# A change to a kernel

A Trainium2 kernel in raw Bass. Each change is traced through the code before it is run; then its result is given, and at the end why.

## The inputs

From the reference program:

~~~python
kernel_name = 'mk_gnn_resnorm_d1_gnn_r64_a62aba'
_drawn_inputs = setup_inputs
def setup_inputs(seed: int=0):
    np.random.seed(seed)
    _w = jnp.asarray
    def _rec_inputs():
        import jax
        import jax.numpy as jnp
        _gk = jax.random.key(seed)
        x = -0.0003713 + 1 * jax.random.normal(jax.random.fold_in(_gk, 1), (100000, 128), jnp.float32)
        src = jax.random.randint(jax.random.fold_in(_gk, 2), (50000,), 0, 100000, jnp.int32)
        dst = jnp.minimum((100000 * jax.random.uniform(jax.random.fold_in(_gk, 3), (50000,)) ** 2.0).astype(jnp.int32), 99999)
        _o = jnp.argsort(dst, stable=True)
        src = src[_o]
        dst = dst[_o]
        edge_attr_64 = 0.000155561 + 1.00019 * jax.random.normal(jax.random.fold_in(_gk, 11), (50000, 64), jnp.float32)
        return (x, src, dst, edge_attr_64)
    x, src, dst, edge_attr_64 = _rec_inputs()
    def _L0_gnn_setup():
        import jax, jax.numpy as jnp
        import numpy as np
        N, E, D, ED = (100000, 9375, 128, 64)
        RMS_EPS = 1.1920929e-07
        DEG_POWER = 0.5
        key = jax.random.key(seed)
        ks = jax.random.split(key, 12)
        s = 0.05
        return {'x': jax.random.normal(ks[0], (N, D), jnp.float32), 'edge_index': jax.random.randint(ks[1], (2, E), 0, N, jnp.int32), 'edge_attr': jax.random.normal(ks[2], (E, ED), jnp.float32), 'W1n': jax.random.normal(ks[3], (D, D), jnp.float32) * s, 'b1n': jnp.zeros((D,), jnp.float32), 'W2n': jax.random.normal(ks[4], (D, D), jnp.float32) * s, 'b2n': jnp.zeros((D,), jnp.float32), 'W1e': jax.random.normal(ks[5], (ED, D), jnp.float32) * s, 'b1e': jnp.zeros((D,), jnp.float32), 'W2e': jax.random.normal(ks[6], (D, D), jnp.float32) * s, 'b2e': jnp.zeros((D,), jnp.float32), 'gin_eps': jnp.float32(0.0), 'rms_w': jnp.ones((D,), jnp.float32)}
    _L0_gnn_all = _L0_gnn_setup()
    _L0_gnn_in = {k: v for k, v in _L0_gnn_all.items() if k in ('W1n', 'b1n', 'W2n', 'b2n', 'W1e', 'b1e', 'W2e', 'b2e', 'gin_eps', 'rms_w')}
    del _L0_gnn_all
    return {'x': x, 'src': src, 'dst': dst, 'edge_attr_64': edge_attr_64, 'L0_gnn_W1n': _L0_gnn_in['W1n'], 'L0_gnn_b1n': _L0_gnn_in['b1n'], 'L0_gnn_W2n': _L0_gnn_in['W2n'], 'L0_gnn_b2n': _L0_gnn_in['b2n'], 'L0_gnn_W1e': _L0_gnn_in['W1e'], 'L0_gnn_b1e': _L0_gnn_in['b1e'], 'L0_gnn_W2e': _L0_gnn_in['W2e'], 'L0_gnn_b2e': _L0_gnn_in['b2e'], 'L0_gnn_gin_eps': _L0_gnn_in['gin_eps'], 'L0_gnn_rms_w': _L0_gnn_in['rms_w']}
def setup_inputs(seed=0):
    import zlib
    import numpy as np
    out = dict(_drawn_inputs(seed))
    spreads = {'L0_gnn_b1n': (0.0, 0.413),
     'L0_gnn_b2n': (0.0, 0.1),
     'L0_gnn_b1e': (0.0, 2.0),
     'L0_gnn_b2e': (0.0, 2.0),
     'L0_gnn_rms_w': (1.0, 0.2)}
    factors = {'edge_attr_64': 6.833, 'L0_gnn_W1e': 6.826, 'L0_gnn_W2e': 5.415}
    for name, (base, spread) in spreads.items():
        noise = np.random.default_rng([zlib.crc32(name.encode()), seed]).standard_normal(out[name].shape)
        drawn = base * np.exp(spread * noise) if base else spread * noise
        out[name] = jnp.asarray(drawn.astype(out[name].dtype))
    for name, factor in factors.items():
        out[name] = (out[name] * factor).astype(out[name].dtype)
    return out
~~~

## The kernel

This version passes the check below. Parts that the changes do not touch are left out, as marked.

~~~python
import concourse.bass as bass
from concourse import mybir
from contextlib import ExitStack
class Count:
    def __init__(self, i, per, base, first=1, last=2):
        self.i, self.per, self.base, self.first, self.last = i, per, base, first, last
    def __add__(self, k):
        return Count(self.i, self.per, self.base + k, self.first, self.last)
    def __sub__(self, k):
        return Count(self.i, self.per, self.base - k, self.first, self.last)
    def __mul__(self, k):
        return Count(self.i, self.per * k, self.base * k, self.first, self.last)
# ... lines 13 to 21 left out
def build(nc, x, src, dst, edge_attr, W1n, b1n, W2n, b2n, W1e, b1e, W2e, b2e, gin_eps, rms_w, out):
    f32 = mybir.dt.float32
    bf16 = mybir.dt.bfloat16
    f16 = mybir.dt.float16
    i32 = mybir.dt.int32
    ALU = mybir.AluOpType
    ACT = mybir.ActivationFunctionType
    P = 128
    N, D = x.shape
    E, ED = edge_attr.shape
    RMS_EPS = 1.1920929e-07
    EPS_FLOOR = 1e-12
    LN_EPS = 1e-05
    TB = 4
    W = TB * P
    G = 7
    T = -(-E // (P * G * 2 * TB)) * G * 2 * TB
    TG = T // G
    SEG = P * TG
    BATCHES = T // TB
    GB = TG // TB
# ... lines 43 to 54 left out
    assert TG % CHUNK == 0 and T % CHUNK == 0
    DR = 4
    JOIN_STEP = 5
    JOIN_AT = 8
# ... lines 59 to 66 stand in the diff
    HIGHS = -(-N // KEYS)
# ... lines 68 to 74 stand in the diff
    BN = 16
    SPB = BN // TB
    BROWS = BN * P
    BLOCKS = -(-N // BROWS)
    LASTC = (N - (BLOCKS - 1) * BROWS) // P
    assert 0 < LASTC < BN and NREM
# ... lines 81 to 92 left out
    with ExitStack() as ctx:
        def sb(name, shape, dt=f32):
            return ctx.enter_context(nc.sbuf_tensor(name, shape, dt))
        def sem(name):
            return ctx.enter_context(nc.semaphore(name))
        def sems(name, n):
            return [sem(f"{name}{i}") for i in range(n)]
        ident = sb("ident", [P, P])
        iota_i = sb("iota_i", [P, HIGH], i32)
        iota_h = sb("iota_h", [P, HIGH], f16)
        key_i = sb("key_i", [P, KCH], i32)
        key_no = sb("key_no", [P, KCH])
        iota_x = sb("iota_x", [P, COLS], f16)
# ... lines 106 to 108 left out
        w1n = sb("w1n", [D, D])
# ... lines 110 to 113 left out
        eps1 = sb("eps1", [P, 1])
        eps_abs = sb("eps_abs", [P, 1])
        eps_sign = sb("eps_sign", [P, 1])
        eps_inv = sb("eps_inv", [P, 1])
        rms_eps = sb("rms_eps", [P, 1])
        ln_eps = sb("ln_eps", [P, 1])
        bias_r = sb("bias_r", [3, 2, D])
        bias_p = sb("bias_p", [3, 3, 2, D], bf16)
        bias = sb("bias", [P, 2, TB, D], bf16)
        sca_i = sb("sca_i", [P, T], i32)
        fin_i = sb("fin_i", [P, G], i32)
        same = sb("same", [P, G, P])
        joined = sb("joined", [P, G, D])
        thr_i = sb("thr_i", [1, BLOCKS], i32)
        counting = ctx.enter_context(ExitStack())
        def sb(name, shape, dt=f32):
            return counting.enter_context(nc.sbuf_tensor(name, shape, dt))
        hi_i = sb("hi_i", [P, T], i32)
# ... lines 132 to 139 stand in the diff
            return listing.enter_context(nc.sbuf_tensor(name, shape, dt))
        temps = [sb(name, [P, T]) for name in ("gidx", "far", "sca_f", "eqn", "new", "fst", "start", "left", "keep")]
        gidx, far, sca_f, eqn, new, fst, start, left, keep = temps
        listing.close()
        def sb(name, shape, dt=f32):
            return ctx.enter_context(nc.sbuf_tensor(name, shape, dt))
        staged = sb("staged", [P, STAGES, CHUNK, D])
        persistent, early = ctx, ctx.enter_context(ExitStack())
        def sb(name, shape, dt=f32):
            return early.enter_context(nc.sbuf_tensor(name, shape, dt))
        xs = sb("xs", [P, XS, TB, D])
        zeros = sb("zeros", [P, BN, D])
# ... lines 152 to 157 stand in the diff
        high_b = sb("high_b", [BATCHES, W], f16)
        low_m = sb("low_m", [P, P])
        up_m = sb("up_m", [P, P])
        segs = sb("segs", [P, 6, G])
        fin_no_i = sb("fin_no_i", [P, 1], i32)
        fin_no = sb("fin_no", [P, 1])
        flags = sb("flags", [P, 2, G])
        fin_f = sb("fin_f", [P, G])
        block_i = sb("block_i", [1, BLOCKS], i32)
        block_f = sb("block_f", [1, BLOCKS])
        thr_f = sb("thr_f", [1, BLOCKS])
        tops_i = sb("tops_i", [1, G - 1], i32)
        tops_f = sb("tops_f", [1, G - 1])
        src_x = sb("src_x", [P, T], i32)
        src_top = sb("src_top", [P, T])
        cont = sb("cont", [P, T])
        length = sb("length", [P, T])
        deg = sb("deg", [P, DR, TB])
        root = sb("root", [P, 2, TB])
        ds = sb("ds", [P, 2, TB])
# ... lines 178 to 191 stand in the diff
        cand_i = sb("cand_i", [P, CANDS], i32)
        cand_part_i = sb("cand_part_i", [P, 2, CANDS], i32)
        cand_key = sb("cand_key", [P, CANDS])
        cand_new = sb("cand_new", [P, CANDS])
        cand_own = sb("cand_own", [P, CANDS])
        cand_len = sb("cand_len", [P, CANDS])
        cand_len_i = sb("cand_len_i", [P, CANDS], i32)
        cand_low_i = sb("cand_low_i", [P, CANDS], i32)
        summing.close()
        def sb(name, shape, dt=f32):
            return early.enter_context(nc.sbuf_tensor(name, shape, dt))
# ... lines 203 to 209 left out
        def sb(name, shape, dt=f32):
            return persistent.enter_context(nc.sbuf_tensor(name, shape, dt))
# ... lines 212 to 233 left out
        ps = [ctx.enter_context(nc.psum_tensor(f"bank{i}", [P, 512], f32)) for i in range(8)]
# ... lines 235 to 238 left out
        dst_in = sem("dst_in")
        tops_in = sem("tops_in")
        thr_ready = sem("thr_ready")
        ea_padded = sem("ea_padded")
        wts_in = sem("wts_in")
        bias_in = sem("bias_in")
        consts = sem("consts")
# ... lines 246 to 248 left out
        dchain = sem("dchain")
        bias_ready = sem("bias_ready")
        iota_set = sem("iota_set")
        dst_set = sem("dst_set")
        dst_cols = sem("dst_cols")
        src_parts = sem("src_parts")
        src_cols = sem("src_cols")
        high_turned = sem("high_turned")
        high_ready = sem("high_ready")
        high_out = sem("high_out")
        high_hot = sem("high_hot")
        steps_ready = sem("steps_ready")
        counted = sem("counted")
        cnt_ready = sem("cnt_ready")
        cnt_turned = sem("cnt_turned")
        digits_ready = sem("digits_ready")
        cand_in = sem("cand_in")
        cand_found = sem("cand_found")
        cand_summed = sem("cand_summed")
        ends_ready = sem("ends_ready")
        ends_turned = sem("ends_turned")
        eps_ready = sem("eps_ready")
        lists_ready = sem("lists_ready")
# ... lines 272 to 329 left out
        def at(n):
            return n.value() if isinstance(n, Count) else n
        def need(eng, s, value):
            if isinstance(value, Count):
                assert value.per * value.first + value.base > 0
            if not (isinstance(value, int) and value <= 0):
                eng.wait_ge(s, at(value))
        def apart(eng, passed):
            eng.sem_inc(passed, 1)
        def run(eng, total, unroll, step, tail=0, peel=0):
            rounds = total // unroll - peel
            for n in range(unroll):
                step(n, n % unroll)
            with eng.Fori(1, rounds) as i:
                for u in range(unroll):
                    step(Count(i, unroll, u, 1, rounds), u)
            for n in range(rounds * unroll, total + tail):
                step(n, n % unroll)
        def run_nodes(eng, step, tail, begin=0):
# ... lines 349 to 386 left out
        ZERO_DMAS = ZERO_TILES + 2
        WEIGHTS = 8
        COUNTS = ((0, 1), (6, 7))
# ... lines 390 to 396 stand in the diff
            return 1 if q * 2 >= GB else 3 if pair_rows(q) else 2
        def ea_loaded(b):
            q = b // 2
            return 16 * sum(ea_dmas(k) for k in range(q % ER, q + 1, ER))
        ag_zero = agg_d[0:NPP * P, :].rearrange("(p i) d -> p i d", p=P)
        def block_rows(t, B):
            lo, w = (N - BROWS * (B + 1), BN) if B < BLOCKS - 1 else (NREM, LASTC)
# ... lines 404 to 410 left out
        def _(sp):
            def src_rows(lo, hi, s, n, landed):
                sp.dma_start(src_x[lo:hi, s * TG:s * TG + n],
                             bass.AP(src.tensor, (G - 1 - s) * SEG + lo * TG, [[TG, hi - lo], [1, n]])).then_inc(landed, 16)
# ... lines 415 to 640 left out
        def _(act):
            def dst_rows(lo, hi, s, first, n):
                act.dma_start(dst_x[lo:hi, s, first:first + n],
                              bass.AP(dst.tensor, (G - 1 - s) * SEG + lo * TG + first - 1, [[TG, hi - lo], [1, n]])
                              ).then_inc(dst_in, 16)
# ... lines 646 to 652 left out
            act.wait_ge(consts, 4)
            act.activation(iota_h[:, :], iota_i[:, :], ACT.Copy).then_inc(iota_set, 1)
            act.wait_ge(src_parts, 1)
            act.activation(src_key[:, :], src_key_i[:, :], ACT.Copy).then_inc(src_cols, 1)
# ... lines 657 to 673 stand in the diff
                act.activation(eaT[:, u % 2, :], ps[2][0:ED, :], ACT.Copy).then_inc(eaT_ready, 1)
            def edge_step(b):
                m, r = b - 3, (b - 3) % 2
                if 0 <= m < BATCHES:
                    act.wait_ge(root_ready, m + 1)
                    need(act, weighed, m - 1)
                    act.activation(ds[:, r, :], root[:, r, :], ACT.Copy, scale=eps_inv[:, 0:1]).then_inc(ds_ready, 1)
                if b < BATCHES:
                    act.wait_ge(h_done, b + 1)
                    need(act, m_done, b - 1)
                    act.activation(he[:, b % 2, :], ps[3][:, :], ACT.Relu, bias=b1e_c[:, 0:1]).then_inc(h_ready, 1)
# ... lines 685 to 713 left out
            def node_step(n, u):
# ... lines 715 to 745 left out
                for m, w in scaled_steps(n, u, 20, 16):
                    v, B, o, h = w % ZR, m // SPB, (w // SPB) % OR, (w % SPB) * TB
                    share = 3 if solo(m) else 1 if not isinstance(B, int) or B < SPLIT else 2 if B < BLOCKS - 2 else 1 if B < BLOCKS - 1 else 2 if m < STEPS - 1 else 0
                    act.wait_ge(offset_ready, at(B + 1))
                    if h == 0:
                        need(act, out_sent[o], B // OR * 16)
                    for j in range(TB - share, TB):
                        last = act.activation(on[:, o, h + j, :], z[:, v, j, :], ACT.Identity,
                                              bias=offset[:, v // SPB, h + j:h + j + 1],
# ... lines 755 to 761 left out
        def _(dve):
            done = [0]
            def link(ins):
                done[0] += 1
                ins.then_inc(dchain, 1)
                dve.wait_ge(dchain, done[0])
            dve.memset(dst_x[:, :, :], NO_NODE).then_inc(dst_padded, 1)
            dve.memset(zeros[:, :, :], 0.0).then_inc(zero_set, 1)
            dve.memset(ea[ROWS:P, :, :, :], 0.0).then_inc(ea_padded, 1)
            dve.memset(rms_eps[:, :], RMS_EPS)
            link(dve.memset(ln_eps[:, :], LN_EPS * RMS_EPS))
# ... lines 773 to 781 stand in the diff
            dve.tensor_scalar(src_key_i[:, :], src_x[:, :], KEYS - 1, None, ALU.bitwise_and)
# ... lines 783 to 815 stand in the diff
                dve.wait_ge(highq_in[0], 16)
                for c in range(KCH):
# ... lines 818 to 929 stand in the diff
                    need(dve, root_ready, b - DR + 1)
                if j == TB // 2:
                    dve.wait_ge(second_counted, b + 1)
                return dve.scalar_tensor_tensor(picked[:, j, :], iota_x[:, :], src_top[:, b * TB + j:b * TB + j + 1],
                                                count_bank(b, j), ALU.is_equal, ALU.mult,
                                                accum_out=deg[:, b % DR, j:j + 1])
            def floor_degrees(b):
                dve.wait_ge(deg_picked, b + 1)
                dve.scalar_tensor_tensor(deg[:, b % DR, :], deg[:, b % DR, :], 1.0, length[:, b * TB:(b + 1) * TB],
                                         ALU.max, ALU.mult).then_inc(deg_floored, 1)
            def invert_degrees(b):
                dve.wait_ge(deg_floored, b + 1)
                dve.reciprocal(deg[:, b % DR, :], deg[:, b % DR, :]).then_inc(deg_ready, 1)
            def sum_tile(b, j):
# ... lines 944 to 951 left out
                dve.scalar_tensor_tensor(sums[:, q, k, :], sums[:, (q - (k == 0)) % SUMP, (k - 1) % (2 * TB), :],
                                         cont[:, t:t + 1], weights[:, b % 2, j, :],
                                         ALU.mult, ALU.add).then_inc(summed, 1)
# ... lines 955 to 1020 left out
            def node_step(n, u):
# ... lines 1022 to 1085 left out
                if live(m, STEPS) and solo(m):
                    B, o, h = m // SPB, (v // SPB) % OR, (v % SPB) * TB
                    if h == 0:
                        dve.wait_ge(rstd_ready, at(B + 1))
                        need(dve, out_sent[o], B // OR * 16)
                    dve.tensor_scalar(on[:, o, h, :], z[:, v, 0, :], neg_mean[:, v // SPB, h:h + 1],
                                      rstd[:, v // SPB, h:h + 1], ALU.add, ALU.mult).then_inc(fin_ready, 1)
# ... lines 1093 to 1106 left out
        def _(pe):
            pe.wait_ge(ident_s, 1)
            pe.wait_ge(src_cols, 1)
            for j in range(TB):
# ... lines 1111 to 1131 stand in the diff
                need(pe, deg_picked if half else first_picked, b - 1)
                for tile in range(half * TB // 2, (half + 1) * TB // 2):
                    for c in range(KCH):
                        last = pe.matmul(count_bank(b, tile), picks[:, s, c, tile * P:(tile + 1) * P], digits[:, c, :],
                                         start=c == 0, stop=c == KCH - 1)
                last.then_inc(second_counted if half else first_counted, 1)
# ... lines 1138 to 1143 left out
            def edge_step(b, u):
                s, r = u % 2, (u - 1) % 2
                if live(b, BATCHES):
                    pe.wait_ge(eaT_ready, at(b + 1))
                    need(pe, h_ready, b)
                    need(pe, joined_ready, (b - 1 - JOIN_STEP) // GB)
                    pe.matmul(ps[3][:, :], w1e[:, :], eaT[:, s, :], start=True, stop=True).then_inc(h_done, 1)
# ... lines 1151 to 1154 left out
                if live(b - 1, BATCHES):
# ... lines 1156 to 1158 left out
                    pe.wait_ge(h_ready, at(b))
# ... lines 1160 to 1165 left out
                if live(b, BATCHES):
                    pick_counts(b, s, 1)
            def join_tails(s, b):
                q, k = ((s + 1) * TG - 1) // (2 * TB) % SUMP, ((s + 1) * TG - 1) % (2 * TB)
                pe.wait_ge(summed, (s + 1) * TG)
# ... lines 1171 to 1184 stand in the diff
            pe.wait_ge(digits_ready, 1)
            turn_inputs(0, 0)
            for b in range(BATCHES + JOIN_STEP + 1):
                edge_step(b, b)
            pe.wait_ge(msg_ready, BATCHES)
            pe.wait_ge(deg_picked, BATCHES)
            pe.wait_ge(joined_ready, G)
            def node_step(n, u):
                m, s = n - 4, (u - 4) % 2
                if live(m, STEPS):
# ... lines 1195 to 1197 left out
                    pe.wait_ge(hn_ready, at(m + 1))
# ... lines 1199 to 1203 left out
                if live(m, STEPS):
                    B, xsl, asl, h = place(m, u - 1)
                    pe.wait_ge(xn_in[xsl], at(block_loads(B, XR)))
# ... lines 1207 to 1242 left out
~~~

## The check

Each version is built for the chip and then run in the instruction-level simulator with its race detector on. The run must end, and the outputs must be finite and agree with the reference within bounds. A version can fail by a data race, a semaphore race, a deadlock, NaN or inf, wrong values, a read of memory that it has not written, or a refusal by the build. The simulator fills memory that was never written with NaN and refuses most reads of bytes that still belong to an earlier tile. The race detector takes semaphore waits and drains, with what follows from them, as order. Queue order serves between TensorE's matmuls and transposes, except in the row-tile case below; on another engine it does not order a compute instruction's write after an earlier compute instruction's read, whatever the distance. It also counts as data races, when nothing orders them, two engines on one PSUM bank and 32-partition quadrant, reads included; two matmuls from different row tiles of one tiling mode into one bank and quadrant; and two Pool instructions in which different Q7 cores both read or both write the same 16 partitions, the cores being counted from each operand's start partition. A wait on an engine's compute instruction covers its earlier compute instructions. Most reads of SBUF or PSUM bytes last written under another tensor's name are refused, padding included.

## Change 1, to the kernel above

~~~diff
--- before.py
+++ after.py
@@ -59,8 +59,11 @@
     ROWS = FULL_P // 32 * 32
     SKIP = 1000000.0
     BIG = 65536.0
-    HIGH = -(-N // P)
+    LOW = 2 * P
+    HIGH = -(-N // LOW)
     HIGH += HIGH % 2
+    CS = 4
+    LISTS_AT, TURN_AT, JOINS_AT, OPS = 3, 36, 42, 2
     CHUNK_BITS = 2
     KCH = 1 << CHUNK_BITS
     KEYS = KCH * P
@@ -68,7 +71,7 @@
     DIGIT = 2048
     CANDS = -(-E // DIGIT)
     COLS = HIGHS + CANDS
-    assert COLS <= W // 2 and HIGH <= HIGHS * KCH and DIGIT * CANDS < 65504
+    assert COLS <= W // 2 and 2 * HIGH <= HIGHS * KCH and HIGH <= W and DIGIT * CANDS < 65504
     assert E < 65504 and (N + P) * 2 < 2 ** 24
     NPP = N // P
     NREM = N - NPP * P
@@ -132,8 +135,6 @@
         lo_i = sb("lo_i", [P, T], i32)
         src_key_i = sb("src_key_i", [P, T], i32)
         src_top_i = sb("src_top_i", [P, T], i32)
-        oh_hi = sb("oh_hi", [P, 2, TB, HIGH], f16)
-        steps = sb("steps", [P, 2, TB, P], f16)
         counting.close()
         listing = ctx.enter_context(ExitStack())
         def sb(name, shape, dt=f32):
@@ -152,6 +153,7 @@
         dst_x = sb("dst_x", [P, G, TG + 2], i32)
         dst_hi = sb("dst_hi", [P, T])
         dst_step = sb("dst_step", [P, T])
+        dst_low = sb("dst_low", [P, BATCHES])
         src_key = sb("src_key", [P, T])
         gidx_i = sb("gidx_i", [P, G, TG], i32)
         dst_f = sb("dst_f", [P, G, TG + 2])
@@ -178,14 +180,23 @@
         digits = sb("digits", [P, KCH, COLS], f16)
         ea = sb("ea", [P, ER, 2 * TB, ED])
         highq = sb("highq", [P, ER, 2 * W], f16)
+        stepping = early.enter_context(ExitStack())
+        def sb(name, shape, dt=f32):
+            return stepping.enter_context(nc.sbuf_tensor(name, shape, dt))
+        steps = sb("steps", [P, CS, TB, LOW], f16)
+        stepping.close()
+        def sb(name, shape, dt=f32):
+            return early.enter_context(nc.sbuf_tensor(name, shape, dt))
         picks = sb("picks", [P, 2, KCH, W], f16)
         summing = early.enter_context(ExitStack())
         def sb(name, shape, dt=f32):
             return summing.enter_context(nc.sbuf_tensor(name, shape, dt))
-        cnt = sb("cnt", [P, HIGH])
-        cnt_i = sb("cnt_i", [P, HIGHS * KCH], i32)
-        digit_i = sb("digit_i", [P, HIGHS * KCH], i32)
+        oh_hi = sb("oh_hi", [P, CS, TB, HIGH], f16)
+        cnt = sb("cnt", [P, 2, HIGH])
+        cnt_i = sb("cnt_i", [P, 2, HIGH], i32)
+        digit_i = sb("digit_i", [P, 2, HIGH], i32)
         change = sb("change", [P, P])
+        corner = sb("corner", [P, 2, P])
         ones_f = sb("ones_f", [P, P])
         rows_b = sb("rows_b", [P, 3, G, P])
         masked = sb("masked", [P, G, P])
@@ -390,7 +401,7 @@
         def count_bank(b, j):
             return ps[COUNTS[b % 2][j // 2]][:, j % 2 * (W // 2):j % 2 * (W // 2) + COLS]
         DST_DMAS = G + 2
-        ROW_BANKS = ((2, 3), (0, 1), (6, 7))
+        ROW_BANKS = ((2, 3), (4, 5), (6, 7))
         def pair_rows(q):
             return max(0, min(2 * TB, LAST_T - q * 2 * TB)) if q * 2 < GB else 0
         def ea_dmas(q):
@@ -657,17 +668,17 @@
             act.activation(src_top[:, :], src_top_i[:, :], ACT.Copy).then_inc(src_cols, 1)
             act.wait_ge(high_turned, 1)
             act.activation(high_b[:, :], ps[2][0:BATCHES, :], ACT.Copy).then_inc(high_ready, 1)
+            act.wait_ge(dst_in, DST_DMAS * 16)
+            act.activation(dst_f[:, :, :], dst_x[:, :, :], ACT.Copy).then_inc(dst_set, 1)
             act.wait_ge(dst_cols, 1)
             act.wait_ge(iota_set, 1)
             def count_step(b, u):
-                s = u % 2
-                need(act, counted, b - 1)
-                for j in range(TB):
-                    act.activation(steps[:, s, j, :], iota_h[:, 0:P], ACT.Sign,
+                s = u % CS
+                need(act, counted, b - CS + 1)
+                for j in range(TB - 1):
+                    act.activation(steps[:, s, j, :], iota_h[:, 0:LOW], ACT.Sign,
                                    bias=dst_step[:, bass.ds(at(b * TB + j), 1)]).then_inc(steps_ready, 1)
-            run(act, BATCHES, 2, count_step)
-            act.wait_ge(dst_in, DST_DMAS * 16)
-            act.activation(dst_f[:, :, :], dst_x[:, :, :], ACT.Copy).then_inc(dst_set, 1)
+            run(act, BATCHES, CS, count_step)
             def take_inputs(b, u):
                 act.wait_ge(eaT_done, at(b + 1))
                 need(act, h_done, b - 1)
@@ -773,9 +784,10 @@
             def by_group(tile):
                 return tile[:, :].rearrange("p (g t) -> p g t", t=TG)
             dve.wait_ge(dst_in, DST_DMAS * 16)
-            dve.tensor_scalar(by_group(hi_i), dst_x[:, :, 1:TG + 1], 7, None, ALU.arith_shift_right)
-            link(dve.tensor_scalar(by_group(lo_i), dst_x[:, :, 1:TG + 1], P - 1, None, ALU.bitwise_and))
+            dve.tensor_scalar(by_group(hi_i), dst_x[:, :, 1:TG + 1], 8, None, ALU.arith_shift_right)
+            link(dve.tensor_scalar(by_group(lo_i), dst_x[:, :, 1:TG + 1], LOW - 1, None, ALU.bitwise_and))
             dve.tensor_copy(dst_hi[:, :], hi_i[:, :])
+            dve.tensor_copy(dst_low[:, :], lo_i[:, :].rearrange("p (b j) -> p b j", j=TB)[:, :, TB - 1])
             dve.tensor_scalar(dst_step[:, :], lo_i[:, :], -1.0, 0.5, ALU.mult, ALU.add).then_inc(dst_cols, 1)
             dve.wait_ge(src_first, 48)
             dve.wait_ge(src_rest, 16 * (G - 1))
@@ -783,33 +795,212 @@
             dve.tensor_scalar(src_top_i[:, :], src_x[:, :], 7 + CHUNK_BITS, None, ALU.arith_shift_right).then_inc(src_parts, 1)
             dve.wait_ge(iota_set, 1)
             dve.wait_ge(dst_cols, 1)
-            def count_step(b, u):
-                s = u % 2
-                need(dve, counted, b - 1)
+            dve.wait_ge(src_cols, 2)
+            dve.wait_ge(consts, 11)
+            dve.wait_ge(dst_set, 1)
+            here, before, after = dst_f[:, :, 1:TG + 1], dst_f[:, :, 0:TG], dst_f[:, :, 2:TG + 2]
+            gidx_g, far_g, sca_g, eqn_g, new_g, fst_g, start_g, left_g, keep_g = [by_group(t) for t in temps]
+            def make_lists():
+                dve.tensor_copy(gidx_g, gidx_i[:, :, :])
+                yield
+                dve.memset(keep[:, :], 1.0)
+                yield
+                dve.tensor_tensor(new_g, here, before, ALU.not_equal)
+                yield
+                dve.tensor_tensor(by_group(cont), here, before, ALU.is_equal)
+                yield
+                link(dve.tensor_tensor(eqn_g, here, after, ALU.is_equal))
+                yield
+                dve.memset(keep_g[:, :, 0:1], 0.0)
+                yield
+                dve.memset(by_group(cont)[:, :, 0:1], 0.0)
+                yield
+                dve.tensor_scalar(far[:, :], gidx[:, :], -BIG, None, ALU.add)
+                yield
+                link(dve.tensor_tensor(fst[:, :], gidx[:, :], new[:, :], ALU.mult))
+                yield
+                dve.tensor_tensor_scan(start[:, :], keep[:, :], fst[:, :], 0.0, ALU.mult, ALU.max)
+                yield
+                dve.scalar_tensor_tensor(sca_g, eqn_g, SKIP, here, ALU.mult, ALU.add)
+                yield
+                link(dve.scalar_tensor_tensor(left[:, :], eqn[:, :], -1.0, far[:, :], ALU.add, ALU.mult))
+                yield
+                dve.tensor_copy(sca_i[:, :], sca_f[:, :])
+                yield
+                for k in (1, 2, 4, 8, 16, 32):
+                    link(dve.tensor_tensor(left_g[:, :, 0:TG - k], left_g[:, :, 0:TG - k], left_g[:, :, k:TG], ALU.max))
+                    yield
+                dve.tensor_copy(rows_b[:, 0, :, :], dst_f[:, :, TG:TG + 1].to_broadcast([P, G, P]))
+                yield
+                dve.tensor_copy(rows_b[:, 1, :, :], start_g[:, :, TG - 1:TG].to_broadcast([P, G, P]))
+                yield
+                dve.tensor_copy(rows_b[:, 2, :, :], left_g[:, :, 0:1].to_broadcast([P, G, P])).then_inc(ends_ready, 1)
+                yield
+                dve.tensor_copy(block_f[:, :], block_i[:, :])
+                yield
+                dve.memset(thr_f[:, :], 1.0)
+                yield
+                dve.wait_ge(tops_in, 16)
+                link(dve.tensor_copy(tops_f[:, :], tops_i[:, :]))
+                yield
+                for k in range(G - 1):
+                    link(dve.scalar_tensor_tensor(thr_f[:, :], block_f[:, :], tops_f[:, k:k + 1], thr_f[:, :],
+                                                  ALU.is_le, ALU.add))
+                    yield
+                dve.tensor_scalar(thr_i[:, :], thr_f[:, :], 16.0, None, ALU.mult).then_inc(thr_ready, 1)
+                yield
+                dve.wait_ge(consts, 11)
+                dve.tensor_copy(key_no[:, :], key_i[:, :])
+                yield
+                dve.memset(bias[:, :, :, :], 0.0)
+                yield
+                dve.tensor_copy(fin_no[:, :], fin_no_i[:, :])
+                yield
+                dve.wait_ge(bias_in, 32)
+                for k in range(3):
+                    link(dve.tensor_copy(bias_p[:, k, :, :], bias_r[:, :, :]))
+                    yield
+                    if k < 2:
+                        link(dve.tensor_tensor(bias_r[:, :, :], bias_r[:, :, :], bias_p[:, k, :, :], ALU.subtract))
+                        yield
+                link(dve.tensor_scalar(bias_p[:, 0, :, :], bias_p[:, 0, :, :], ident[0:3, 0:1], None, ALU.mult))
+                yield
+                for k in range(1, 3):
+                    link(dve.scalar_tensor_tensor(bias_p[:, 0, :, :], bias_p[:, k, :, :], ident[0:3, k:k + 1],
+                                                  bias_p[:, 0, :, :], ALU.mult, ALU.add))
+                    yield
+                dve.tensor_copy(bias[0:3, :, :, :], bias_p[:, 0, :, :].unsqueeze(2).to_broadcast([3, 2, TB, D])
+                                ).then_inc(bias_ready, 1)
+                yield
+            def turned(k):
+                for first, n in ((0, TB), (TB, G - TB)):
+                    yield (slice(first, first + n),
+                           ps[ROW_BANKS[k][first // TB]][:, 0:n * P].rearrange("p (g q) -> p g q", q=P))
+            def make_joins():
+                dve.wait_ge(ends_turned, 1)
+                tail = dst_f[:, :, TG:TG + 1]
+                for g, row in turned(0):
+                    dve.tensor_tensor(same[:, g, :], row, tail[:, g, :].to_broadcast([P, row.shape[1], P]), ALU.is_equal)
+                    yield
+                for g, row in turned(1):
+                    dve.tensor_reduce(segs[:, 0, g], row, mybir.AxisListType.X, ALU.max)
+                    yield
+                for g, row in turned(2):
+                    last = dve.tensor_reduce(segs[:, 1, g], row, mybir.AxisListType.X, ALU.max)
+                    yield
+                link(last)
+                for s in range(1, G - 1):
+                    dve.tensor_tensor(segs[:, 0, G - 1 - s:G - s], segs[:, 0, G - 1 - s:G - s], segs[:, 0, G - s:G - s + 1], ALU.max)
+                    yield
+                    link(dve.tensor_tensor(segs[:, 1, s:s + 1], segs[:, 1, s:s + 1], segs[:, 1, s - 1:s], ALU.max))
+                    yield
+                for k, mask in ((1, low_m), (2, up_m)):
+                    for g, row in turned(k):
+                        last = dve.tensor_tensor(masked[:, g, :], row, mask[:, :].unsqueeze(1).to_broadcast([P, row.shape[1], P]),
+                                                 ALU.mult)
+                        yield
+                    link(last)
+                    link(dve.tensor_reduce(segs[:, 1 + k, :], masked[:, :, :], mybir.AxisListType.X, ALU.max))
+                    yield
+                link(dve.tensor_tensor(masked[:, :, :], same[:, :, :], up_m[:, :].unsqueeze(1).to_broadcast([P, G, P]), ALU.mult))
+                yield
+                dve.tensor_reduce(segs[:, 4, :], masked[:, :, :], mybir.AxisListType.X, ALU.max)
+                yield
+                dve.tensor_tensor(segs[:, 2, 0:G - 1], segs[:, 2, 0:G - 1], segs[:, 0, 1:G], ALU.max)
+                yield
+                link(dve.tensor_tensor(segs[:, 3, 1:G], segs[:, 3, 1:G], segs[:, 1, 0:G - 1], ALU.max))
+                yield
+                dve.tensor_tensor(start_g, start_g, segs[:, 2, :].unsqueeze(2).to_broadcast([P, G, TG]), ALU.max)
+                yield
+                link(dve.tensor_tensor(left_g, left_g, segs[:, 3, :].unsqueeze(2).to_broadcast([P, G, TG]), ALU.max))
+                yield
+                link(dve.tensor_tensor(start[:, :], start[:, :], left[:, :], ALU.add))
+                yield
+                link(dve.tensor_scalar(length[:, :], start[:, :], -1.0, BIG + 1.0, ALU.mult, ALU.add))
+                yield
+                for k in range(CANDS):
+                    c = (G - 1 - k * DIGIT // SEG) * TG + k * DIGIT % TG
+                    last = dve.scalar_tensor_tensor(cand_own[:, k:k + 1], gidx[:, c:c + 1], k * DIGIT + 1.0, length[:, c:c + 1],
+                                                    ALU.is_equal, ALU.mult)
+                    yield
+                dve.memset(ones_f[:, :], 1.0).then_inc(cand_found, 1)
+                yield
+                tail = dst_f[:, :, TG]
+                dve.tensor_scalar(flags[:, 0, :], segs[:, 4, :], 0.0, None, ALU.is_equal)
+                yield
+                dve.tensor_scalar(flags[:, 1, :], tail, float(N), None, ALU.is_lt)
+                yield
+                link(dve.tensor_scalar(fin_f[:, :], tail, fin_no[:, 0:1], None, ALU.subtract))
+                yield
+                link(dve.tensor_tensor(flags[:, 0, :], flags[:, 0, :], flags[:, 1, :], ALU.mult))
+                yield
+                link(dve.tensor_tensor(fin_f[:, :], fin_f[:, :], flags[:, 0, :], ALU.mult))
+                yield
+                link(dve.tensor_scalar(fin_f[:, :], fin_f[:, :], fin_no[:, 0:1], None, ALU.add))
+                yield
+                dve.tensor_copy(fin_i[:, :], fin_f[:, :]).then_inc(lists_ready, 1)
+                yield
+                dve.wait_ge(cand_in, 16)
+                dve.tensor_scalar(cand_part_i[:, 0, :], cand_i[:, :], KEYS - 1, None, ALU.bitwise_and)
+                yield
+                dve.tensor_scalar(cand_part_i[:, 1, :], cand_i[:, :], 7 + CHUNK_BITS, None, ALU.arith_shift_right)
+                yield
+                dve.tensor_copy(iota_x[:, 0:HIGHS], iota_h[:, 0:HIGHS])
+                yield
+                dve.memset(cand_new[:, 0:1], 1.0)
+                yield
+                link(dve.tensor_tensor(cand_new[:, 1:CANDS], cand_i[:, 1:CANDS], cand_i[:, 0:CANDS - 1], ALU.not_equal))
+                yield
+                dve.tensor_copy(cand_key[:, :], cand_part_i[:, 0, :])
+                yield
+                dve.tensor_copy(iota_x[:, HIGHS:COLS], cand_part_i[:, 1, :])
+                yield
+                dve.wait_ge(wts_in, 16 * WEIGHTS)
+                link(dve.tensor_scalar(eps1[:, :], eps1[:, :], 1.0, None, ALU.add))
+                yield
+                dve.tensor_scalar(eps_sign[:, :], eps1[:, :], 0.0, 2.0, ALU.is_ge, ALU.mult)
+                yield
+                link(dve.scalar_tensor_tensor(eps_abs[:, :], eps1[:, :], -1.0, eps1[:, :], ALU.mult, ALU.max))
+                yield
+                link(dve.tensor_scalar(eps_abs[:, :], eps_abs[:, :], EPS_FLOOR, None, ALU.max))
+                yield
+                link(dve.scalar_tensor_tensor(eps1[:, :], eps_sign[:, :], -1.0, eps_abs[:, :], ALU.add, ALU.mult))
+                yield
+                dve.tensor_scalar(w1n[:, :], w1n[:, :], eps1[:, 0:1], None, ALU.mult)
+                yield
+                dve.reciprocal(eps_inv[:, :], eps1[:, :]).then_inc(eps_ready, 1)
+                yield
+            lists, joins = make_lists(), make_joins()
+            def count_step(b):
+                s = b % CS
+                need(dve, counted, b - CS + 1)
                 for j in range(TB):
-                    dve.tensor_scalar(oh_hi[:, s, j, :], iota_h[:, :], dst_hi[:, bass.ds(at(b * TB + j), 1)], None,
-                                      ALU.is_equal).then_inc(high_hot, 1)
-            run(dve, BATCHES, 2, count_step)
-            dve.wait_ge(consts, 11)
-            dve.tensor_copy(key_no[:, :], key_i[:, :])
-            dve.memset(bias[:, :, :, :], 0.0)
-            dve.tensor_copy(fin_no[:, :], fin_no_i[:, :])
-            dve.wait_ge(bias_in, 32)
-            for k in range(3):
-                link(dve.tensor_copy(bias_p[:, k, :, :], bias_r[:, :, :]))
-                if k < 2:
-                    link(dve.tensor_tensor(bias_r[:, :, :], bias_r[:, :, :], bias_p[:, k, :, :], ALU.subtract))
-            link(dve.tensor_scalar(bias_p[:, 0, :, :], bias_p[:, 0, :, :], ident[0:3, 0:1], None, ALU.mult))
-            for k in range(1, 3):
-                link(dve.scalar_tensor_tensor(bias_p[:, 0, :, :], bias_p[:, k, :, :], ident[0:3, k:k + 1],
-                                              bias_p[:, 0, :, :], ALU.mult, ALU.add))
-            dve.tensor_copy(bias[0:3, :, :, :], bias_p[:, 0, :, :].unsqueeze(2).to_broadcast([3, 2, TB, D])
-                            ).then_inc(bias_ready, 1)
+                    t = b * TB + j
+                    if j < TB - 1:
+                        dve.tensor_scalar(oh_hi[:, s, j, :], iota_h[:, :], dst_hi[:, t:t + 1], None,
+                                          ALU.is_equal).then_inc(high_hot, 1)
+                    else:
+                        dve.tensor_scalar(steps[:, s, j, :], iota_h[:, 0:LOW], dst_low[:, b:b + 1], 0.5,
+                                          ALU.is_ge, ALU.subtract)
+                        dve.tensor_scalar(oh_hi[:, s, j, :], iota_h[:, :], dst_hi[:, t:t + 1], 2.0,
+                                          ALU.is_equal, ALU.mult).then_inc(high_hot, 1)
+                    if j % (TB // OPS) == 0 and LISTS_AT <= b:
+                        next(lists if b < JOINS_AT else joins, None)
+            for b in range(BATCHES):
+                if b == TURN_AT:
+                    for _ in lists:
+                        pass
+                count_step(b)
+            for _ in joins:
+                pass
+            dve.tensor_tensor(change[:, 1:P], ident[:, 1:P], ident[:, 0:P - 1], ALU.subtract)
+            dve.tensor_copy(change[:, 0:1], ident[:, 0:1])
+            link(dve.memset(corner[:, :, :], 0.0))
+            dve.tensor_copy(corner[:, 0, 0:1], ident[:, P - 1:P])
+            dve.tensor_scalar(corner[:, 1, 0:1], ident[:, P - 1:P], -1.0, None, ALU.mult)
             dve.wait_ge(counted, BATCHES)
-            dve.tensor_copy(cnt[:, 0:512], ps[0][:, :])
-            dve.tensor_copy(cnt[:, 512:HIGH], ps[1][:, 0:HIGH - 512])
-            dve.tensor_tensor(change[:, 1:P], ident[:, 1:P], ident[:, 0:P - 1], ALU.subtract)
-            dve.tensor_tensor(change[:, 0:1], ident[:, 0:1], ident[:, P - 1:P], ALU.add).then_inc(cnt_ready, 1)
+            dve.tensor_copy(cnt[:, 0, :], ps[0][:, 0:HIGH])
+            dve.tensor_copy(cnt[:, 1, :], ps[1][:, 0:HIGH]).then_inc(cnt_ready, 1)
             def pick_column(b, c):
                 return dve.tensor_scalar(picks[:, b % 2, c, :], highq[:, b // 2 % ER, b % 2 * W:(b % 2 + 1) * W], key_no[:, c:c + 1], None, ALU.is_equal)
             def pick_columns(b):
@@ -818,112 +1009,24 @@
                     last = pick_column(b, c)
                 last.then_inc(picks_ready, 1)
             pick_columns(0)
-            dve.wait_ge(dst_set, 1)
-            here, before, after = dst_f[:, :, 1:TG + 1], dst_f[:, :, 0:TG], dst_f[:, :, 2:TG + 2]
-            gidx_g, far_g, sca_g, eqn_g, new_g, fst_g, start_g, left_g, keep_g = [by_group(t) for t in temps]
-            dve.tensor_copy(gidx_g, gidx_i[:, :, :])
-            dve.memset(keep[:, :], 1.0)
-            dve.tensor_tensor(new_g, here, before, ALU.not_equal)
-            dve.tensor_tensor(by_group(cont), here, before, ALU.is_equal)
-            link(dve.tensor_tensor(eqn_g, here, after, ALU.is_equal))
-            dve.memset(keep_g[:, :, 0:1], 0.0)
-            dve.memset(by_group(cont)[:, :, 0:1], 0.0)
-            dve.tensor_scalar(far[:, :], gidx[:, :], -BIG, None, ALU.add)
-            link(dve.tensor_tensor(fst[:, :], gidx[:, :], new[:, :], ALU.mult))
-            dve.tensor_tensor_scan(start[:, :], keep[:, :], fst[:, :], 0.0, ALU.mult, ALU.max)
-            dve.scalar_tensor_tensor(sca_g, eqn_g, SKIP, here, ALU.mult, ALU.add)
-            link(dve.scalar_tensor_tensor(left[:, :], eqn[:, :], -1.0, far[:, :], ALU.add, ALU.mult))
-            dve.tensor_copy(sca_i[:, :], sca_f[:, :])
-            for k in (1, 2, 4, 8, 16, 32):
-                link(dve.tensor_tensor(left_g[:, :, 0:TG - k], left_g[:, :, 0:TG - k], left_g[:, :, k:TG], ALU.max))
-            dve.tensor_copy(rows_b[:, 0, :, :], dst_f[:, :, TG:TG + 1].to_broadcast([P, G, P]))
-            dve.tensor_copy(rows_b[:, 1, :, :], start_g[:, :, TG - 1:TG].to_broadcast([P, G, P]))
-            dve.tensor_copy(rows_b[:, 2, :, :], left_g[:, :, 0:1].to_broadcast([P, G, P])).then_inc(ends_ready, 1)
-            dve.tensor_copy(block_f[:, :], block_i[:, :])
-            dve.memset(thr_f[:, :], 1.0)
-            dve.wait_ge(tops_in, 16)
-            link(dve.tensor_copy(tops_f[:, :], tops_i[:, :]))
-            for k in range(G - 1):
-                link(dve.scalar_tensor_tensor(thr_f[:, :], block_f[:, :], tops_f[:, k:k + 1], thr_f[:, :],
-                                              ALU.is_le, ALU.add))
-            dve.tensor_scalar(thr_i[:, :], thr_f[:, :], 16.0, None, ALU.mult).then_inc(thr_ready, 1)
-            dve.memset(cnt_i[:, HIGH:HIGHS * KCH], 0)
-            dve.wait_ge(cnt_turned, 1)
-            dve.tensor_scalar(cnt_i[:, 0:512], ps[4][:, :], 0.5, 0.25, ALU.mult, ALU.add)
-            link(dve.tensor_scalar(cnt_i[:, 512:HIGH], ps[5][:, 0:HIGH - 512], 0.5, 0.25, ALU.mult, ALU.add))
-            link(dve.tensor_scalar(digit_i[:, :], cnt_i[:, :], DIGIT - 1, None, ALU.bitwise_and))
-            dve.tensor_copy(digits[:, :, 0:HIGHS], digit_i[:, :].rearrange("p (h c) -> p c h", c=KCH))
-            dve.wait_ge(cand_in, 16)
-            dve.tensor_scalar(cand_part_i[:, 0, :], cand_i[:, :], KEYS - 1, None, ALU.bitwise_and)
-            dve.tensor_scalar(cand_part_i[:, 1, :], cand_i[:, :], 7 + CHUNK_BITS, None, ALU.arith_shift_right)
-            dve.tensor_copy(iota_x[:, 0:HIGHS], iota_h[:, 0:HIGHS])
-            dve.memset(cand_new[:, 0:1], 1.0)
-            link(dve.tensor_tensor(cand_new[:, 1:CANDS], cand_i[:, 1:CANDS], cand_i[:, 0:CANDS - 1], ALU.not_equal))
-            dve.tensor_copy(cand_key[:, :], cand_part_i[:, 0, :])
-            dve.tensor_copy(iota_x[:, HIGHS:COLS], cand_part_i[:, 1, :])
-            dve.wait_ge(ends_turned, 1)
-            def turned(k):
-                for first, n in ((0, TB), (TB, G - TB)):
-                    yield (slice(first, first + n),
-                           ps[ROW_BANKS[k][first // TB]][:, 0:n * P].rearrange("p (g q) -> p g q", q=P))
-            tail = dst_f[:, :, TG:TG + 1]
-            for g, row in turned(0):
-                dve.tensor_tensor(same[:, g, :], row, tail[:, g, :].to_broadcast([P, row.shape[1], P]), ALU.is_equal)
-            for g, row in turned(1):
-                dve.tensor_reduce(segs[:, 0, g], row, mybir.AxisListType.X, ALU.max)
-            for g, row in turned(2):
-                last = dve.tensor_reduce(segs[:, 1, g], row, mybir.AxisListType.X, ALU.max)
-            link(last)
-            for s in range(1, G - 1):
-                dve.tensor_tensor(segs[:, 0, G - 1 - s:G - s], segs[:, 0, G - 1 - s:G - s], segs[:, 0, G - s:G - s + 1], ALU.max)
-                link(dve.tensor_tensor(segs[:, 1, s:s + 1], segs[:, 1, s:s + 1], segs[:, 1, s - 1:s], ALU.max))
-            for k, mask in ((1, low_m), (2, up_m)):
-                for g, row in turned(k):
-                    last = dve.tensor_tensor(masked[:, g, :], row, mask[:, :].unsqueeze(1).to_broadcast([P, row.shape[1], P]),
-                                             ALU.mult)
-                link(last)
-                link(dve.tensor_reduce(segs[:, 1 + k, :], masked[:, :, :], mybir.AxisListType.X, ALU.max))
-            link(dve.tensor_tensor(masked[:, :, :], same[:, :, :], up_m[:, :].unsqueeze(1).to_broadcast([P, G, P]), ALU.mult))
-            dve.tensor_reduce(segs[:, 4, :], masked[:, :, :], mybir.AxisListType.X, ALU.max)
-            dve.tensor_tensor(segs[:, 2, 0:G - 1], segs[:, 2, 0:G - 1], segs[:, 0, 1:G], ALU.max)
-            link(dve.tensor_tensor(segs[:, 3, 1:G], segs[:, 3, 1:G], segs[:, 1, 0:G - 1], ALU.max))
-            dve.tensor_tensor(start_g, start_g, segs[:, 2, :].unsqueeze(2).to_broadcast([P, G, TG]), ALU.max)
-            link(dve.tensor_tensor(left_g, left_g, segs[:, 3, :].unsqueeze(2).to_broadcast([P, G, TG]), ALU.max))
-            link(dve.tensor_tensor(start[:, :], start[:, :], left[:, :], ALU.add))
-            link(dve.tensor_scalar(length[:, :], start[:, :], -1.0, BIG + 1.0, ALU.mult, ALU.add))
-            for k in range(CANDS):
-                c = (G - 1 - k * DIGIT // SEG) * TG + k * DIGIT % TG
-                last = dve.scalar_tensor_tensor(cand_own[:, k:k + 1], gidx[:, c:c + 1], k * DIGIT + 1.0, length[:, c:c + 1],
-                                                ALU.is_equal, ALU.mult)
-            dve.memset(ones_f[:, :], 1.0).then_inc(cand_found, 1)
-            tail = dst_f[:, :, TG]
-            dve.tensor_scalar(flags[:, 0, :], segs[:, 4, :], 0.0, None, ALU.is_equal)
-            dve.tensor_scalar(flags[:, 1, :], tail, float(N), None, ALU.is_lt)
-            link(dve.tensor_scalar(fin_f[:, :], tail, fin_no[:, 0:1], None, ALU.subtract))
-            link(dve.tensor_tensor(flags[:, 0, :], flags[:, 0, :], flags[:, 1, :], ALU.mult))
-            link(dve.tensor_tensor(fin_f[:, :], fin_f[:, :], flags[:, 0, :], ALU.mult))
-            link(dve.tensor_scalar(fin_f[:, :], fin_f[:, :], fin_no[:, 0:1], None, ALU.add))
-            dve.tensor_copy(fin_i[:, :], fin_f[:, :]).then_inc(lists_ready, 1)
             dve.wait_ge(cand_summed, 1)
-            dve.tensor_scalar(cand_len_i[:, :], ps[4][:, 0:CANDS], 0.25, None, ALU.add)
-            link(dve.tensor_tensor(cand_new[:, :], cand_new[:, :], ps[4][:, 0:CANDS], ALU.mult))
+            dve.tensor_scalar(cand_len_i[:, :], ps[2][:, 0:CANDS], 0.25, None, ALU.add)
+            link(dve.tensor_tensor(cand_new[:, :], cand_new[:, :], ps[2][:, 0:CANDS], ALU.mult))
             link(dve.tensor_scalar(cand_low_i[:, :], cand_len_i[:, :], 65536 - DIGIT, None, ALU.bitwise_and))
             link(dve.tensor_copy(cand_len[:, :], cand_low_i[:, :]))
             link(dve.scalar_tensor_tensor(cand_len[:, :], cand_new[:, :], 0.0, cand_len[:, :], ALU.is_gt, ALU.mult))
+            dve.wait_ge(cnt_turned, 1)
+            dve.tensor_scalar(cnt_i[:, 0, :], ps[4][:, 0:HIGH], 0.5, 0.25, ALU.mult, ALU.add)
+            link(dve.tensor_scalar(cnt_i[:, 1, :], ps[5][:, 0:HIGH], 0.5, 0.25, ALU.mult, ALU.add))
+            link(dve.tensor_scalar(digit_i[:, :, :], cnt_i[:, :, :], DIGIT - 1, None, ALU.bitwise_and))
+            for half in range(2):
+                dve.tensor_copy(digits[:, :, 0:HIGHS].rearrange("p (a f) h -> p f a h", f=2)[:, half, :, :],
+                                digit_i[:, half, :].rearrange("p (h a) -> p a h", a=2))
             for c in range(KCH):
                 last = dve.scalar_tensor_tensor(digits[:, c, HIGHS:COLS], cand_key[:, :], key_no[:, c:c + 1], cand_len[:, :],
                                                 ALU.is_equal, ALU.mult)
             last.then_inc(digits_ready, 1)
-            dve.wait_ge(wts_in, 16 * WEIGHTS)
-            link(dve.tensor_scalar(eps1[:, :], eps1[:, :], 1.0, None, ALU.add))
-            dve.tensor_scalar(eps_sign[:, :], eps1[:, :], 0.0, 2.0, ALU.is_ge, ALU.mult)
-            link(dve.scalar_tensor_tensor(eps_abs[:, :], eps1[:, :], -1.0, eps1[:, :], ALU.mult, ALU.max))
-            link(dve.tensor_scalar(eps_abs[:, :], eps_abs[:, :], EPS_FLOOR, None, ALU.max))
-            link(dve.scalar_tensor_tensor(eps1[:, :], eps_sign[:, :], -1.0, eps_abs[:, :], ALU.add, ALU.mult))
-            dve.tensor_scalar(w1n[:, :], w1n[:, :], eps1[:, 0:1], None, ALU.mult)
-            dve.reciprocal(eps_inv[:, :], eps1[:, :]).then_inc(eps_ready, 1)
             dve.memset(sums[:, SUMP - 1, 2 * TB - 1, :], 0.0)
-            dve.wait_ge(src_cols, 2)
             def degree(b, j):
                 if j == 0:
                     dve.wait_ge(first_counted, b + 1)
@@ -1111,21 +1214,35 @@
                 last = pe.transpose(ps[2][0:BATCHES, j * P:(j + 1) * P],
                                     src_key[:, :].rearrange("p (b j) -> p j b", j=TB)[:, j, :], ident[:, :])
             last.then_inc(high_turned, 1)
-            def count_step(b, u):
-                s = u % 2
+            def count_step(b):
+                s = b % CS
                 for j in range(TB):
-                    pe.wait_ge(high_hot, at(b * TB + j + 1))
-                    pe.wait_ge(steps_ready, at(b * TB + j + 1))
-                    first = isinstance(b, int) and b == 0 and j == 0
-                    end = isinstance(b, int) and b == BATCHES - 1 and j == TB - 1
-                    pe.matmul(ps[0][:, :], steps[:, s, j, :], oh_hi[:, s, j, 0:512], start=first, stop=end)
-                    last = pe.matmul(ps[1][:, 0:HIGH - 512], steps[:, s, j, :], oh_hi[:, s, j, 512:HIGH],
-                                     start=first, stop=end)
+                    pe.wait_ge(high_hot, b * TB + j + 1)
+                    pe.wait_ge(steps_ready, b * (TB - 1) + min(j + 1, TB - 1))
+                    first, end = b == 0 and j == 0, b == BATCHES - 1 and j == TB - 1
+                    for half in range(2):
+                        last = pe.matmul(ps[half][:, 0:HIGH], steps[:, s, j, half * P:(half + 1) * P], oh_hi[:, s, j, :],
+                                         start=first, stop=end)
                 last.then_inc(counted, 1)
-            run(pe, BATCHES, 2, count_step, peel=1)
+            def turn_rows():
+                pe.wait_ge(high_ready, 1)
+                pe.wait_ge(ends_ready, 1)
+                for k in range(3):
+                    for s in range(G):
+                        last = pe.transpose(ps[ROW_BANKS[k][s // TB]][:, s % TB * P:(s % TB + 1) * P], rows_b[:, k, s, :],
+                                            ident[:, :])
+                last.then_inc(ends_turned, 1)
+            for b in range(BATCHES):
+                if b == TURN_AT:
+                    turn_rows()
+                count_step(b)
+            pe.wait_ge(cand_found, 1)
+            pe.matmul(ps[2][:, 0:CANDS], ones_f[:, :], cand_own[:, :], start=True, stop=True).then_inc(cand_summed, 1)
             pe.wait_ge(cnt_ready, 1)
-            pe.matmul(ps[4][:, :], change[:, :], cnt[:, 0:512], start=True, stop=True)
-            pe.matmul(ps[5][:, 0:HIGH - 512], change[:, :], cnt[:, 512:HIGH], start=True, stop=True).then_inc(cnt_turned, 1)
+            pe.matmul(ps[4][:, 0:HIGH], change[:, :], cnt[:, 0, :], start=True, stop=False)
+            pe.matmul(ps[4][:, 0:HIGH], corner[:, 0, :], cnt[:, 1, :], start=False, stop=True)
+            pe.matmul(ps[5][:, 0:HIGH], change[:, :], cnt[:, 1, :], start=True, stop=False)
+            pe.matmul(ps[5][:, 0:HIGH], corner[:, 1, :], cnt[:, 0, :], start=False, stop=True).then_inc(cnt_turned, 1)
             pe.wait_ge(wts_in, 16 * WEIGHTS)
             def pick_counts(b, s, half):
                 pe.wait_ge(picks_ready, b + 1)
@@ -1171,14 +1288,6 @@
                 pe.wait_ge(h_ready, min(b + 1, BATCHES))
                 pe.matmul(ps[3][:, 0:D], same[:, s, :], sums[:, q, k, :], start=True, stop=True
                           ).then_inc(tails_summed, 1)
-            pe.wait_ge(ends_ready, 1)
-            for k in range(3):
-                for s in range(G):
-                    last = pe.transpose(ps[ROW_BANKS[k][s // TB]][:, s % TB * P:(s % TB + 1) * P], rows_b[:, k, s, :],
-                                        ident[:, :])
-            last.then_inc(ends_turned, 1)
-            pe.wait_ge(cand_found, 1)
-            pe.matmul(ps[4][:, 0:CANDS], ones_f[:, :], cand_own[:, :], start=True, stop=True).then_inc(cand_summed, 1)
             pe.wait_ge(consts, 11)
             pe.wait_ge(bias_ready, 1)
             pe.wait_ge(lists_ready, 1)
~~~

### Trace

1. The hunks, in order.
 - Constants: `LOW = 256`, `HIGH` from 782 to 392, `CS = 4`, and the interleave points 3, 36, 42. The assert changes with them.
 - SBUF: `oh_hi` and `steps` leave the `counting` region. `dst_low` is new. `steps` sits where `picks` will be. `oh_hi`, `cnt`, `cnt_i`, `digit_i` and the new `corner` sit in `summing`.
 - `ROW_BANKS[1]` goes from (0,1) to (4,5).
 - ACT: `dst_f` is filled before counting; three of four step tiles per batch; ring of 4.
 - DVE: shift by 8, mask 255; list and join work become generators inside an unrolled count; candidate result in bank 2; new digit unpacking; the eps work moves before `digits_ready`.
 - PE: two 392-column halves, `turn_rows` at batch 36, four difference matmuls, candidate matmul into `ps[2]`.

2. Sizes. E=50000 gives T=392, TG=56, BATCHES=98, HIGHS=196, CANDS=25, COLS=221. The assert needs 221<=256, 784<=784 and 392<=512, and all hold. `iota_h[:, 0:LOW]` reads 256 of 392 columns, and `iota_h[:, 0:HIGHS]` reads 196.

3. Is the count still right? ACT gives sign(r-lo+0.5), which is +-1, for j=0..2, with a one-hot of 1. For j=3 DVE gives `is_ge` minus 0.5, which is +-0.5, with a one-hot of 2. The products match. `dst_low[:, b]` holds tile 4b+3, which is t at j=3. Row m>0 of either half is cnt[m]-cnt[m-1], twice the count. Row 0 of half 0 is cnt0[0]+cnt1[127], through `corner[:, 0, 0:1]`. Row 0 of half 1 is cnt1[0]-cnt0[127], through `corner[:, 1, 0:1]`, which is negated. Both are right.

4. Unpacking. Node n lies at partition n&127, half f=(n>>7)&1, column n>>8=2h+a, and chunk c=(n>>7)&3=2a+f. The view `"p (a f) h -> p f a h"` against `"p (h a) -> p a h"` agrees. Column 391 is matched by no real node and accumulates 0, so the removed `cnt_i` memset is not missed.

5. Ring of four. At b=4 ACT and DVE wait `counted` >= 1, so batch 0 has been read. ACT rounds: 98//4=24; batches 0..3 are plain, i=1..24 covers 4..99.
 Correction: `rounds` is 24 and `Fori(1, rounds)` ends before 24, as the following `range(rounds * unroll, total + tail)` starts at 96. So 4..95 is looped and 96, 97 plain. The assert in `need` sees 4+0-3=1>0. PE waits `steps_ready` 3b+min(j+1,3): batch 0 gives 1,2,3,3; batch 50 gives 151..153; the last gives 294, the total. The DVE-written step tile precedes the j=3 one-hot that increments `high_hot`, and a wait on that covers it.

6. Aliases in the first region. `gidx`, `far`, `sca_f`, `eqn` now land on `hi_i`, `lo_i`, `src_key_i`, `src_top_i` during counting. DVE reads of the first two, `dst_low` included, are closed by `dve.wait_ge(dst_cols, 1)`. ACT reads of the last two are closed by `dve.wait_ge(src_cols, 2)`. `gidx_i` is covered by `consts` 11 and `dst_f` by `dst_set`.

7. Does an early wait form a cycle? ACT reaches `dst_set` after `high_turned` and `dst_in`, before `dst_cols`. PE reaches `high_turned` after `src_cols`, which needs `src_parts`, issued by DVE before the new waits. At batch 36 DVE drains `lists` (66 pieces were offered earlier) and increments `ends_ready`; PE has finished 0..35 and then transposes. DVE enters `joins` at 42 and waits `ends_turned`. No cycle. The producers of `tops_in`, `bias_in`, `cand_in`, `wts_in` and `consts` are left out.

8. `link(last)` after a `yield`: count instructions now stand between `last` and its wait. No other `dchain` increment comes between, so the number waited for still includes `last`. Within each group of work moved into the generators, the other former links keep their relative places.

9. PSUM. Counting holds banks 0 and 1; the transposes use 2..7. Bank 2 was read by ACT for `high_b`, closed by `pe.wait_ge(high_ready, 1)`. The candidate matmul rewrites bank 2 after `cand_found`, which follows every `turned` read. Banks 4 and 5 are rewritten after `cnt_ready`, also past those reads. Both DVE reads of bank 2 precede `digits_ready`, on which PE waits before `turn_inputs`. Within banks 4 and 5 `start=True` then `start=False` is a proper group by the Trainium skill's PSUM page: the first clears the bits, the second adds.

10. `steps` under `picks`: both are 8192 bytes. `pick_columns(0)` writes after `dve.wait_ge(counted, BATCHES)`, by which time PE has read every step tile and ACT has written its last. `picks` is written before it is read.

11. `corner` and `change`: `link(memset corner)` covers the `change` writes and orders the column writes after the memset. `cnt_ready` sits on a later DVE instruction and covers all of them.

12. The removed tail. The eps links used to stand between `last.then_inc(digits_ready, 1)` and `dve.memset(sums[:, SUMP - 1, 2 * TB - 1, :], 0.0)`. They are gone, so is the memset ordered after DVE's own last reads? Those reads are `digit_i`, `cand_key` and `cand_len`, all in `summing`, whose bytes are reused after `summing.close()`. Offsets in `summing`: `oh_hi` 0..12544, `cnt` ..15680, `cnt_i` ..18816, `digit_i` ..21952, `change`, `corner`, `ones_f` ..24000, `rows_b` ..34752, `masked` ..38336, candidates to about 39300. The memset covers 512 bytes. If `sums` came first with SUMP 3 or 4 it would fall at 11776 or 15872, on `oh_hi` or `cnt_i`, whose reads are waited for (`counted`, and the link on `digit_i`). With SUMP 5 it would fall on `digit_i`, unwaited. The place of `sums` and SUMP are in left-out lines, so this remains possible but unproved. Later DVE writes sit behind `first_counted`, which PE gives after `digits_ready`.

13. Space: `iota_i`/`iota_h` shrink by 2340 bytes, `dst_low` adds 392, and `summing` grows by about 13.6 KB inside a region shared with the edge tensors. The total cannot be formed. `lists_ready`, `eps_ready` and `thr_ready` now come during counting; their unseen consumers cannot be checked. PE's edge work still waits for `digits_ready`.

14. Weighing: arithmetic, ring, banks and printed waits all close. The one open place is the unwaited `sums` memset over `digit_i` or the candidate bytes, a data race only under one layout. The riskiest new access otherwise is the list temporaries over the count inputs, closed by `dve.wait_ge(src_cols, 2)` and `dve.wait_ge(dst_cols, 1)`. The forecast is a pass, with a data race as the main alternative.

Verdict before the run: it passes the check (chance of passing: 73 in 100).

### Result

The version passed the check. It also gave the right result on a Trainium2 chip.

## Why change 1 passed

A near version failed with a data race:

~~~text
RaceCondition: Single-core race (core 0)
WRITE(corner) without proper synchronization with prior op WRITE(corner) which is DVE instruction #626, but this WRITE is only synchronized with DVE instructions through #603.
Prior Instruction I-9671 : DVE Memset out=[dt.float32@corner_set:[[256, 128], [1, 256]]] mode=Const constant=0 
Current Instruction I-9672 : DVE TensorCopy out=[dt.float32@corner_set:[[256, 128], [1, 1]]] in=[dt.float32@ident_set+127:[[128, 128], [1, 1]]]  update:S[dchain]++1
~~~

From that version to this one:

~~~diff
--- before.py
+++ after.py
@@ -996,6 +996,6 @@
             dve.tensor_tensor(change[:, 1:P], ident[:, 1:P], ident[:, 0:P - 1], ALU.subtract)
             dve.tensor_copy(change[:, 0:1], ident[:, 0:1])
-            dve.memset(corner[:, :, :], 0.0)
-            link(dve.tensor_copy(corner[:, 0, 0:1], ident[:, P - 1:P]))
+            link(dve.memset(corner[:, :, :], 0.0))
+            dve.tensor_copy(corner[:, 0, 0:1], ident[:, P - 1:P])
             dve.tensor_scalar(corner[:, 1, 0:1], ident[:, P - 1:P], -1.0, None, ALU.mult)
             dve.wait_ge(counted, BATCHES)
~~~

The easiest place to break is the building of `corner`. `memset(corner[:, :, :], 0.0)` writes both [P, P] planes, then two one-column writes overwrite part of them on the same engine. The rule, shown by the message, is that a DVE write over bytes of an earlier DVE write needs a semaphore wait or an explicit drain between them; queue position is not accepted as order.

This version has `link(dve.memset(corner[:, :, :], 0.0))`. `link` adds `dchain` and waits for the new total, so both the `tensor_copy` to `corner[:, 0, 0:1]` and the `tensor_scalar` to `corner[:, 1, 0:1]` start after the zeros have landed.

The near version put `link` on the `tensor_copy`. Its wait came after that copy, so nothing held the copy back: the message names Memset I-9671 (DVE #626) and TensorCopy I-9672, synchronized only through #603. The printed `update:S[dchain]++1` on the copy is the misplaced link.

Further on, `cnt_ready` on the second `cnt` copy covers the column writes before PE reads `corner`. The moved list temporaries are held by `dve.wait_ge(src_cols, 2)` and `dve.wait_ge(dst_cols, 1)`, and bank 2's reuse by `high_ready` and `cand_found`.

The trace in hindsight. The forecast was right. Step 11 decided the point the near version breaks: the linked memset orders the column writes. One detail of step 7 is false: `make_lists` yields 44 times, so with two slots a batch from batch 3 its 22nd piece raises `ends_ready` in batch 13 and its last piece is issued in batch 24. The drain at batch 36 finds nothing left, and the finding of no cycle stands. Step 5 corrects its own loop count: 4 to 95 in the loop, 96 and 97 plain. Step 4's "accumulates 0" rests on `NO_NODE`, which is left out; the digit there is unused anyway, since the last node gives 99999 >> 8 = 390. Step 12 left the `sums` memset open on a left-out layout, and step 13 the space and the unseen consumers. The pass settles the space, and for this layout shows no race reported at that memset. Recounted: 66 slots offered before batch 36, 8192 bytes, 13576 bytes of growth in `summing`.

To carry over. When a change adds a buffer that is filled whole and then patched on the vector engine, check that the wait stands after the fill and before the first patch, not on the patch itself.
